# A change to a kernel

A Trainium2 kernel in raw Bass. Each change is traced through the code before it is run; then its result is given, and at the end why.

## The inputs

From the reference program:

~~~python
kernel_name = 'mk_adaln_d1_jaxref_r8_50c447'
~~~

The reference program's inputs, by name, type and shape:

~~~text
L0_attn_x: float32 [8, 256, 128]
L0_attn_W_dq: float32 [32, 128]
L0_attn_W_uq: float32 [128, 32]
L0_attn_W_dkv: float32 [32, 128]
L0_attn_W_uk: float32 [128, 32]
L0_attn_W_uv: float32 [128, 32]
L0_attn_W_o: float32 [128, 128]
L0_ffn_router_w: float32 [128, 8]
L0_ffn_expert_bias: float32 [8]
L0_ffn_w1: float32 [8, 128, 128]
L0_ffn_w2: float32 [8, 128, 128]
L0_ffn_w3: float32 [8, 128, 128]
L0_ffn_sw1: float32 [128, 128]
L0_ffn_sw2: float32 [128, 128]
L0_ffn_sw3: float32 [128, 128]
L0_c: float32 [8, 128]
L0_wmod: float32 [128, 768]
~~~

## The kernel

This version passes the check below. Parts that the changes do not touch are left out, as marked.

~~~python
import concourse.bass as bass
import concourse.mybir as mybir
from contextlib import ExitStack
F32 = mybir.dt.float32
BF16 = mybir.dt.bfloat16
ALU = mybir.AluOpType
ACT = mybir.ActivationFunctionType
AX = mybir.AxisListType
B, T, C = 8, 256, 128
NH, HS = 16, 8
E, X = 8, 9
TI = T // 128
PARTS = 3
ROWS = PARTS * PARTS * HS
MROWS = ROWS + PARTS
SPAN = NH * T
RING = 4
UNITS = 12
GROUPS = NH // 4
SCALE = float(HS) ** -0.5
# ... lines 21 to 37 stand in the diff
def at(b, per, k=0):
    return b * per + k + 1
def wait(eng, sem, value):
    if not (isinstance(value, int) and value <= 0):
        eng.wait_ge(sem, value)
def alone(eng):
    eng.nop(nofuse=True)
def cols(b, width, start=0, n=None):
    return bass.ds(b * width + start, width if n is None else n)
def ring(b, start=0, n=SPAN):
    return bass.ds((b % RING) * SPAN + start, n)
def over_slots(eng, slot):
    for t in range(0, STEADY.start):
        slot(t)
    with eng.Fori(STEADY.start, STEADY.stop) as t:
        slot(t)
# ... lines 54 to 59 stand in the diff
        if step == s and (not isinstance(b, int) or 0 <= b < B):
            yield b, k
def wait_turn(pe, turns, me, b):
    order = list(turns)
    step = turns[me][0]
    found = []
    for name, (at_step, sem, per, k) in turns.items():
        before = step - at_step - (order.index(name) >= order.index(me))
        back = before // STEPS
        if isinstance(b, int):
            back = min(back, B - 1 - b)
            if b + back < 0:
                continue
        found.append((back * STEPS + at_step, order.index(name), back, sem, per, k))
    if found:
        _, _, back, sem, per, k = max(found)
        pe.wait_ge(sem, at(b + back, per, k))
def build(nc, x, W_dq, W_uq, W_dkv, W_uk, W_uv, W_o, router_w, expert_bias,
          w1, w2, w3, sw1, sw2, sw3, c, wmod, out):
    ctx = ExitStack()
    with ctx:
        def sb(name, shape, dt=F32):
            return ctx.enter_context(nc.sbuf_tensor(name, shape, dt))
# ... lines 83 to 85 left out
        ident = sb("ident", [128, 128])
        ident_bf = sb("ident_bf", [128, 128], BF16)
        causal = sb("causal", [128, 4, 128], BF16)
        ones_rows = sb("ones_rows", [PARTS, SPAN], BF16)
        neg_half = sb("neg_half", [128, TI])
        earlier = sb("earlier", [128, E, E])
        wdq = sb("wdq", [32, C]); wuq = sb("wuq", [C, 32]); wdkv = sb("wdkv", [32, C])
        wuk = sb("wuk", [C, 32]); wuv = sb("wuv", [C, 32]); wo = sb("wo", [C, C])
        wuqT = sb("wuqT", [32, C]); woT = sb("woT", [C, C])
        w_qT = sb("w_qT", [C, C]); w_q = sb("w_q", [C, C]); v_eff = sb("v_eff", [32, C])
        k_effT = sb("k_effT", [32, C]); w_kT = sb("w_kT", [C, C]); w_vT = sb("w_vT", [C, C])
        c_sb = sb("c_sb", [B, C]); cT = sb("cT", [C, B]); c_tanh = sb("c_tanh", [C, B])
        c_sig = sb("c_sig", [C, B]); c_silu = sb("c_silu", [C, B]); c_wide = sb("c_wide", [C, B, C])
        wm = sb("wm", [C, 6 * C])
        mod = sb("mod", [C, 4, B])
        gate_att = sb("gate_att", [128, B * C])
        gate_ffn = sb("gate_ffn", [128, B * C])
        router = sb("router", [C, E]); bias = sb("bias", [128, E])
        w_up = sb("w_up", [C, X, 2, C]); w_down = sb("w_down", [C, X, C])
        x_sb = sb("x_sb", [128, B * TI * C]); x2_sb = sb("x2_sb", [128, B * TI * C])
        v_sb = sb("v_sb", [128, B * TI * C])
        q_stack = sb("q_stack", [MROWS, RING * SPAN], BF16)
# ... lines 108 to 119 left out
        mx_rows = sb("mx_rows", [PARTS * NH * TI, 128], BF16)
        probs = sb("probs", [128, 6, 512])
        v_ones = sb("v_ones", [128, TI, NH, 32])
        yT = sb("yT", [128, 2, T])
        y_rec = sb("y_rec", [128, TI, 4]); y = sb("y", [128, TI, NH, HS])
        y_gated = sb("y_gated", [128, TI, C])
        r_max = sb("r_max", [128, TI]); r_in = sb("r_in", [128, TI, E]); r_exp = sb("r_exp", [128, TI, E])
        r_sum = sb("r_sum", [128, TI]); r_rec = sb("r_rec", [128, TI]); score = sb("score", [128, TI, E])
# ... lines 128 to 154 stand in the diff
            sp.dma_start(w_up[:, E, 0, :], sw1).then_inc(S["ld_up"], DMA)
            sp.dma_start(w_up[:, E, 1, :], sw3).then_inc(S["ld_up"], DMA)
            sp.dma_start(w_down[:, 0:E, :], w2.rearrange("e h d -> h e d")).then_inc(S["ld_down"], DMA)
            sp.dma_start(w_down[:, E, :], sw2).then_inc(S["ld_down"], DMA)
            sp.wait_ge(S["k_fill"], 1)
# ... lines 160 to 171 stand in the diff
                                     src.unsqueeze(0).to_broadcast([PARTS, HS, SPAN])).then_inc(S["stacked"], DMA)
# ... lines 173 to 179 stand in the diff
            over_slots(sp, slot)
            sp.wait_ge(S["stored"], B * DMA)
        @block.gpsimd
        def _(pool):
            g = nc.gpsimd
            g.memset(ident[:], 0.0).then_inc(S["k_ident"], 1)
            g.memset(ident_bf[:], 0.0).then_inc(S["k_ident"], 1)
            pool.wait_ge(S["k_ident"], 2)
# ... lines 188 to 194 stand in the diff
            g.memset(v_ones[:], 0.0).then_inc(S["k_rest"], 1)
            pool.wait_ge(S["k_mask"], 1)
            g.affine_select(out=causal[:], in_=causal[:], compare_op=ALU.is_ge, fill=MASKED, base=0,
                            pattern=[[0, 4], [-1, 128]], channel_multiplier=1).then_inc(S["k_mask"], 1)
            pool.wait_ge(S["k_rest"], 3)
            g.affine_select(out=earlier[:], in_=earlier[:], compare_op=ALU.is_gt, fill=0.0, base=0,
                            pattern=[[1, E], [-1, E]], channel_multiplier=0).then_inc(S["k_rest"], 1)
            g.memset(v_ones[:, :, :, HS], 1.0).then_inc(S["k_rest"], 1)
            pool.wait_ge(S["k_rest"], 5)
            def inv_std(n, b):
                pool.wait_ge(S[f"ln{n}_mv"], at(b, 1))
                alone(pool)
                g.tensor_scalar(var_eps[n - 1][:], mean_var[n - 1][:, :, 1], EPS, None, ALU.add)\
                 .then_inc(S[f"ln{n}_ve"], 1)
                pool.wait_ge(S[f"ln{n}_ve"], at(b, 1))
                wait(pool, S[f"ln{n}_norm"], b)
                g.tensor_tensor(rstd[n - 1][:], var_eps[n - 1][:], neg_half[:], ALU.pow)\
                 .then_inc(S[f"ln{n}_rstd"], 1)
# ... lines 213 to 221 left out
            def slot(t):
                for s in range(STEPS):
                    for b, _ in due(t, s, PV - 2):
                        pool.wait_ge(S["v_saved"], at(b, 1))
                        wait(pool, S["pv_ready"], b * GROUPS)
                        alone(pool)
                        g.tensor_copy(v_ones[:, :, :, 0:HS],
                                      v_sb[:, cols(b, TI * C)].rearrange("p (i h d) -> p i h d", i=TI, h=NH))\
# ... lines 230 to 242 stand in the diff
                         .then_inc(S["part3"], 1)
                    for b, _ in due(t, s, M_SPLIT):
                        m = mx[:].rearrange("p h i -> p (h i)")
                        pool.wait_ge(S["s1_max"], at(b, UNITS, UNITS - 1))
                        wait(pool, S["mT_ready"], b)
                        alone(pool)
                        g.tensor_scalar(mx_parts[:, 0], m, -1.0, None, ALU.mult).then_inc(S["m_part1"], 1)
# ... lines 250 to 253 left out
                        g.tensor_scalar(mx_parts[:, 1], mx_rest[:, 0], -1.0, None, ALU.mult)\
                         .then_inc(S["m_part2"], 1)
                        pool.wait_ge(S["m_part2"], at(b, 1))
                        g.tensor_tensor(mx_rest[:, 1], mx_rest[:, 0], mx_parts[:, 1], ALU.add)\
                         .then_inc(S["m_rest2"], 1)
                        pool.wait_ge(S["m_rest2"], at(b, 1))
                        alone(pool)
                        g.tensor_scalar(mx_parts[:, 2], mx_rest[:, 1], -1.0, None, ALU.mult)\
# ... lines 262 to 282 stand in the diff
                if isinstance(b, int) and b == 0 and u == 0:
                    act.wait_ge(S["ga_done"], 4)
                wait(act, S["pv_ready"], at(b, GROUPS, (u - 6) // 3))
                a.activation(probs[:, u % 6, :], P_EXP[u % 2][:], ACT.Exp, scale=SCALE).then_inc(S["s2_exp"], 1)
            def slot(t):
                for s in range(STEPS):
                    for b, u in due(t, s, EXP, UNITS):
                        exps(b, u)
                    for b, n in due(t, s, UP, X):
                        act.wait_ge(S["up_ready"], at(b, X, n))
                        wait(act, S["silued"], at(b, X, n - 2))
                        a.activation(g_tanh[:, n % 2, :], P_UP[n % 2][:, 0:T], ACT.Tanh, scale=0.5)\
                         .then_inc(S["tanhed"], 1)
# ... lines 296 to 314 stand in the diff
                        a.activation(yT[:, g % 2, :], P_BACK[:, 0:T], ACT.Copy).then_inc(S["yT_saved"], 1)
                    for b, _ in due(t, s, X_T):
                        act.wait_ge(S["xT_ready"], at(b, 1))
                        wait(act, S["v_ready"], b)
                        a.activation(hT[:], P_FRONT[:, 0:T], ACT.Identity, bias=mod[:, 0, bass.ds(b, 1)],
                                     scale=mod[:, 1, bass.ds(b, 1)]).then_inc(S["hT_ready"], 1)
                    for b, _ in due(t, s, QK):
# ... lines 322 to 325 left out
                    for b, _ in due(t, s, V):
                        act.wait_ge(S["rest1"], at(b, 1))
                        a.activation(qk_parts[:, :, 1, :], qk_rest[:], ACT.Copy).then_inc(S["part2"], 1)
                    for b, _ in due(t, s, M_T):
                        act.wait_ge(S["mT_ready"], at(b, 1))
                        wait(act, S["m_stacked"], b * DMA)
                        a.activation(mx_rows[:], P_FRONT[0:96, 0:64].bitcast(BF16), ACT.Copy)\
# ... lines 333 to 368 stand in the diff
                    dst = (gate_att if n < 2 else gate_ffn)[:, half * 512:half * 512 + 512]
# ... lines 370 to 380 stand in the diff
                     .then_inc(S["ga_done"], 1)
            def ln_stats(n, b, src):
                wait(dve, S[f"ln{n}_norm"], b)
                alone(dve)
                for i in range(TI):
                    last = v.bn_stats(stats[n - 1][:, i], src[:, cols(b, TI * C, i * C, C)])
                last.then_inc(S[f"ln{n}_stats"], 1)
                dve.wait_ge(S[f"ln{n}_stats"], at(b, 1))
                alone(dve)
                for i in range(TI):
                    last = v.bn_aggr(mean_var[n - 1][:, i], stats[n - 1][:, i])
                last.then_inc(S[f"ln{n}_mv"], 1)
            def ln_norm(n, b, src, used):
                dve.wait_ge(S[f"ln{n}_rstd"], at(b, 1))
                wait(dve, S[used], b)
                for i in range(TI):
                    last = v.tensor_scalar(xn[n - 1][:, i], src[:, cols(b, TI * C, i * C, C)],
# ... lines 398 to 403 stand in the diff
                    wait(dve, S["m_part3"], b)
                if u < 4:
# ... lines 406 to 418 stand in the diff
            def shift_logits(b):
                src = P_BACK[:, 0:TI * E].rearrange("p (i e) -> p i e", i=TI)
                dve.wait_ge(S["r_ready"], at(b, 1))
# ... lines 422 to 428 stand in the diff
                step("r_scored", b, v.tensor_tensor(score[:], r_exp[:],
# ... lines 430 to 435 stand in the diff
                step("r_equal", b, v.tensor_tensor(equal[:], other, own, ALU.is_equal))
# ... lines 437 to 444 stand in the diff
                for s in range(STEPS):
                    for b, u in due(t, s, MAX, UNITS):
                        row_max(b, u)
                    for b, n in due(t, s, HID, X):
                        hidden_of(b, n)
                    for b, n in due(t, s, UP, X):
                        dve.wait_ge(S["tanhed"], at(b, X, n))
                        wait(dve, S["hid_ready"], at(b, X, n - 2))
                        v.scalar_tensor_tensor(act_g[:, n % 2, :], g_tanh[:, n % 2, :], 1.0,
                                               P_UP[n % 2][:, 0:T], ALU.add, ALU.mult)\
                         .then_inc(S["silued"], 1)
                    for b, _ in due(t, s, QK):
# ... lines 457 to 462 left out
                        v.tensor_copy(v_sb[:, cols(b, TI * C)], P_FRONT[:, 0:TI * C]).then_inc(S["v_saved"], 1)
                    for b, g in due(t, s, Y_T, GROUPS, 3):
                        src = P_BACK[:, 0:T].rearrange("p (i h r) -> p i h r", i=TI, h=4)
# ... lines 466 to 474 left out
                    for b, _ in due(t, s, RES):
                        dve.wait_ge(S["y_norm"], at(b, GROUPS, GROUPS - 1))
                        wait(dve, S["x2_ready"], b)
                        v.tensor_tensor(y_gated[:], y[:].rearrange("p i h d -> p i (h d)"),
                                        gate_att[:, cols(b, C)].unsqueeze(1).to_broadcast([128, TI, C]),
                                        ALU.mult).then_inc(S["y_gate"], 1)
                        dve.wait_ge(S["y_gate"], at(b, 1))
                        v.tensor_tensor(x2_sb[:, cols(b, TI * C)], x_sb[:, cols(b, TI * C)],
                                        y_gated[:].rearrange("p i c -> p (i c)"), ALU.add)\
                         .then_inc(S["x2_ready"], 1)
                        dve.wait_ge(S["x2_ready"], at(b, 1))
# ... lines 486 to 510 stand in the diff
        @block.tensor
        def _(pe):
# ... lines 513 to 567 stand in the diff
            def exp_unit(b, u):
                wait(pe, S["s2_exp"], b * UNITS + u - 1)
                if u == 0:
                    pe.wait_ge(S["m_stacked"], b * DMA + DMA)
                    if isinstance(b, int) and b == 0:
                        pe.wait_ge(S["ld_ones"], RING * DMA)
                g, r = divmod(u, 3)
                if r < 2:
                    for j in range(2):
                        h = 4 * g + 2 * r + j
                        last = mm(P_EXP[u % 2][:, j * T:j * T + T], k_stack[:, ring(b, h * T, 128)],
                                  q_stack[:, ring(b, h * T, T)], start=True, stop=True)
                else:
                    for j in range(4):
                        h = 4 * g + j
                        last = mm(P_EXP[u % 2][:, j * 128:j * 128 + 128],
# ... lines 584 to 586 left out
            def probs_v(b, g):
# ... lines 588 to 597 left out
                for j in range(4):
                    unit = probs[:, (3 * g + j // 2) % 6, :]
                    last = mm(P_BACK[32 * j:32 * j + 32, 0:T], v_ones[:, 0, 4 * g + j, :],
                              unit[:, (j % 2) * T:(j % 2) * T + T], start=False, stop=True,
                              skip_group_check=True)
                last.then_inc(S["pv_ready"], 1)
            def y_back(b, g):
                pe.wait_ge(S["yT_saved"], at(b, GROUPS, g))
                wait_turn(pe, back, f"y{g}", b)
                for i in range(TI):
                    last = tr(P_BACK[:, i * 128:i * 128 + 128], yT[:, g % 2, i * 128:i * 128 + 128], ident[:])
                last.then_inc(S["ytr_ready"], 1)
            def slot(t):
                for s in range(STEPS):
                    for b, u in due(t, s, EXP, UNITS):
                        exp_unit(b, u)
                    for b, n in due(t, s, UP, X):
# ... lines 615 to 637 stand in the diff
                        for i in range(TI):
                            last = tr(P_FRONT[:, i * 128:i * 128 + 128], xn[0][:, i, :], ident[:])
# ... lines 640 to 645 stand in the diff
                        wait_turn(pe, front, "v", b)
                        for i in range(TI):
                            last = mm(P_FRONT[:, i * C:i * C + C], hT[:, i * 128:i * 128 + 128], w_vT[:],
                                      start=True, stop=True)
                        last.then_inc(S["v_ready"], 1)
# ... lines 651 to 664 stand in the diff
                    for b, g in due(t, s, Y_T, GROUPS, 3):
                        y_back(b, g)
                    for b, _ in due(t, s, H_T):
                        pe.wait_ge(S["ln2_norm"], at(b, 1))
                        wait_turn(pe, back, "h", b)
                        for i in range(TI):
                            last = tr(P_BACK[:, i * 128:i * 128 + 128], xn[1][:, i, :], ident[:])
                        last.then_inc(S["h2x_ready"], 1)
# ... lines 673 to 678 stand in the diff
                    for b, _ in due(t, s, M_T):
                        pe.wait_ge(S["m_part3"], at(b, 1))
                        wait_turn(pe, front, "m", b)
                        tr(P_FRONT[0:96, 0:64].bitcast(BF16), mx_parts[:].rearrange("p i m -> p (i m)"),
                           ident_bf[:]).then_inc(S["mT_ready"], 1)
                    if isinstance(t, int) and t == 1 and s % 3 == 1:
                        gate_table(s // 3)
            pe.wait_ge(S["k_mask"], 2)
# ... lines 687 to 703 left out
~~~

## The check

Each version is built for the chip and then run in the instruction-level simulator with its race detector on. The run must end, and the outputs must be finite and agree with the reference within bounds. A version can fail by a data race, a semaphore race, a deadlock, NaN or inf, wrong values, a read of memory that it has not written, or a refusal by the build. The simulator fills memory that was never written with NaN and refuses most reads of bytes that still belong to an earlier tile.

## Change 1, to the kernel above

~~~diff
--- before.py
+++ after.py
@@ -21,17 +21,18 @@
 EPS = 1e-5
 MASKED = -1.0e38
 STEPS = 12
-LN1, X_T, QK, V = 0, 2, 3, 4
-MAX = 8
-M_SPLIT, M_T = 20, 22
-EXP = 24
+LN1, LN1_NORM, X_T, QK, V = 0, 1, 3, 4, 5
+MAX = 10
+M_SPLIT, M_T = 22, 24
+EXP = 26
 PV, Y_T = EXP + 4, EXP + 5
 RES = Y_T + 10
-LN2, H_T, ROUTE = RES + 1, RES + 2, RES + 3
-GW = ROUTE + 2
-UP = GW + 1
-HID, DOWN = UP + 1, UP + 2
-OUT = DOWN + X
+LN2, H_T, ROUTE = RES + 1, RES + 3, RES + 4
+SOFTMAX, COMPARE, GATES = ROUTE + 1, ROUTE + 2, ROUTE + 3
+UP = ROUTE
+HID, DOWN, ADD = UP + 1, UP + 2, UP + 3
+OUT = ADD + X
+EARLY = 4
 SLOTS = B + OUT // STEPS
 STEADY = range(OUT // STEPS + 1, B)
 DMA = 16
@@ -54,6 +55,10 @@
     for t in range(STEADY.stop, SLOTS):
         slot(t)
 def due(t, s, first, count=1, every=1):
+    if first <= V and isinstance(t, int) and t < 2:
+        if t == 0 and s in (first, first + EARLY):
+            yield (s - first) // EARLY, 0
+        return
     for k in range(count):
         slots, step = divmod(first + k * every, STEPS)
         b = t - slots
@@ -128,27 +133,32 @@
         biased = sb("biased", [128, TI, E]); above = sb("above", [128, TI, E, E])
         ahead = sb("ahead", [128, TI, E, E])
         equal = sb("equal", [128, TI, E, E]); rank = sb("rank", [128, TI, E]); gates = sb("gates", [128, TI, E])
-        gates_wide = sb("gates_wide", [128, E, T])
         g_sign, g_neg, g_abs = probs[:, 0, :], probs[:, 1, :], probs[:, 2, :]
-        g_tanh = sb("g_tanh", [128, 2, T]); h_gated = sb("h_gated", [C, 2, T]); act_g = sb("act_g", [128, 2, T]); hidden = sb("hidden", [128, 2, T])
-        f_out = sb("f_out", [128, TI, C]); o_sb = sb("o_sb", [128, TI, C])
+        g_tanh = sb("g_tanh", [128, 2, T]); act_g = sb("act_g", [128, 2, T])
+        hidden = sb("hidden", [128, 2, T])
+        f_sum = sb("f_sum", [128, TI, C]); f_out = sb("f_out", [128, TI, C]); o_sb = sb("o_sb", [128, TI, C])
         bank = [ctx.enter_context(nc.psum_tensor(f"bank{i}", [128, 512], F32)) for i in range(8)]
-        P_MAX, P_EXP, P_UP, P_ACC, P_FRONT, P_BACK = bank[0], bank[1:3], bank[3:5], bank[5], bank[6], bank[7]
-        names = """ld_small ld_c ld_x ld_up ld_down ld_ones k_ident k_mask k_rest k_fill
-            t_setup e_setup t_gate e_gate m_tanh m_sig m_silu m_wide gs_step ga_done
+        P_EXP, P_UP, P_ACC, P_FRONT, P_BACK = bank[1:3], bank[3:5], bank[5], bank[6], bank[7]
+        def max_bank(b, u):
+            if isinstance(b, int) and b < N_SPREAD:
+                return bank[(0, 3, 4)[u % 3]], 3
+            return bank[0], 1
+        names = """ld_small ld_c ld_mod ld_route ld_x ld_x0 ld_up ld_down ld_ones k_ident k_mask k_rest k_fill
+            t_setup cT_saved e_setup w_ready t_gate e_gate m_tanh m_sig m_silu m_wide gs_step ga_done
             ln1_stats ln1_mv ln1_ve ln1_rstd ln1_norm xT_ready hT_ready qk_ready part1 rest1 part2 part3
             v_ready v_saved qk_stored stacked s1_ready s1_max m_part1 m_rest1 m_part2 m_rest2 m_part3
             mT_ready mT_saved m_stacked
             v_placed s2_ready s2_exp s2_masked pv_ready yT_saved ytr_ready y_recip y_norm y_gate x2_ready
             ln2_stats ln2_mv ln2_ve ln2_rstd ln2_norm h2x_ready h2T_ready r_ready r_maxed r_shifted r_exped
             r_summed r_inv r_score r_biased r_ahead r_above r_equal r_tied r_counted r_ranked r_scored gates_ready
-            gw_ready gw_saved up_ready tanhed silued hg_ready hid_ready down_ready f_gated o_ready stored"""
+            up_ready tanhed silued hid_ready down_ready added f_gated o_ready stored"""
         S = {n: sem(n) for n in names.split()}
         block = ctx.enter_context(nc.Block())
         N_SETUP = 4
+        N_SPREAD = 3
         @block.sync
         def _(sp):
-            for dst, src in ((wuq, W_uq), (wo, W_o), (wdq, W_dq), (wuk, W_uk), (wuv, W_uv), (wdkv, W_dkv)):
+            for dst, src in ((wuq, W_uq), (wdq, W_dq), (wuk, W_uk), (wdkv, W_dkv)):
                 sp.dma_start(dst[:], src).then_inc(S["ld_small"], DMA)
             sp.dma_start(w_up[:, 0:E, 0, :], w1.rearrange("e d h -> d e h")).then_inc(S["ld_up"], DMA)
             sp.dma_start(w_up[:, 0:E, 1, :], w3.rearrange("e d h -> d e h")).then_inc(S["ld_up"], DMA)
@@ -160,12 +170,14 @@
             for b in range(RING):
                 sp.dma_start(k_stack[ROWS:MROWS, b * SPAN:(b + 1) * SPAN], ones_rows[:, :]).then_inc(S["ld_ones"], DMA)
             def slot(t):
-                for b, _ in due(t, V, V):
+              for s in range(STEPS):
+                for b, _ in due(t, s, V):
                     sp.wait_ge(S["part3"], at(b, 1))
                     sp.dma_start(qk_dram[bass.ds(b, 1)].rearrange("b s i r t -> r (b s i) t"),
                                  qk_parts[:].rearrange("r s i t -> r (s i) t")).then_inc(S["qk_stored"], DMA)
                     sp.wait_ge(S["qk_stored"], b * DMA + DMA)
                     wait(sp, S["s2_ready"], (b - RING + 1) * UNITS)
+                    wait(sp, S["stacked"], b * 4 * DMA)
                     for i in range(PARTS):
                         src = qk_dram[bass.ds(b, 1), 0, i].rearrange("b (d h) t -> (b d) (h t)", d=HS)
                         sp.dma_start(q_stack[24 * i:24 * i + 24, ring(b)],
@@ -173,7 +185,7 @@
                     src = qk_dram[bass.ds(b, 1), 1].rearrange("b i (d h) t -> (b i d) (h t)", d=HS)
                     sp.dma_start(k_stack[0:ROWS, ring(b)],
                                  src.unsqueeze(0).to_broadcast([PARTS, PARTS * HS, SPAN])).then_inc(S["stacked"], DMA)
-                for b, _ in due(t, OUT % STEPS, OUT):
+                for b, _ in due(t, s, OUT):
                     sp.wait_ge(S["o_ready"], at(b, 1))
                     sp.dma_start(out[bass.ds(b, 1)].rearrange("b (i p) c -> p (b i) c", p=128), o_sb[:, :, :])\
                       .then_inc(S["stored"], DMA)
@@ -188,7 +200,6 @@
             for m in (ident, ident_bf):
                 g.affine_select(out=m[:], in_=m[:], compare_op=ALU.not_equal, fill=1.0, base=0,
                                 pattern=[[-1, 128]], channel_multiplier=1).then_inc(S["k_ident"], 1)
-            g.memset(ones_rows[:], 1.0).then_inc(S["k_fill"], 1)
             g.memset(neg_half[:], -0.5).then_inc(S["k_rest"], 1)
             g.memset(causal[:], 0.0).then_inc(S["k_mask"], 1)
             g.memset(earlier[:], 1.0).then_inc(S["k_rest"], 1)
@@ -230,13 +241,19 @@
                          .then_inc(S["v_placed"], 1)
                     for b, u in due(t, s, EXP, UNITS):
                         mask(b, u)
-                    for b, k in due(t, s, UP, E):
-                        pool.wait_ge(S["gw_saved"], at(b, 4, k // 2))
-                        wait(pool, S["up_ready"], at(b, X, k - 1))
-                        g.tensor_tensor(h_gated[:, k % 2, :], h2T[:], gates_wide[:, k, :], ALU.mult)\
-                         .then_inc(S["hg_ready"], 1)
+                    for b, _ in due(t, s, OUT):
+                        pool.wait_ge(S["added"], at(b, X, X - 1))
+                        wait(pool, S["o_ready"], b)
+                        g.tensor_tensor(f_out[:], f_sum[:],
+                                        gate_ffn[:, cols(b, C)].unsqueeze(1).to_broadcast([128, TI, C]),
+                                        ALU.mult).then_inc(S["f_gated"], 1)
+                        pool.wait_ge(S["f_gated"], at(b, 1))
+                        wait(pool, S["stored"], b * DMA)
+                        g.tensor_tensor(o_sb[:].rearrange("p i c -> p (i c)"), f_out[:].rearrange("p i c -> p (i c)"),
+                                        x2_sb[:, cols(b, TI * C)], ALU.add).then_inc(S["o_ready"], 1)
                     for b, _ in due(t, s, LN1):
-                        inv_std(1, b)
+                        if not (isinstance(b, int) and b == 0):
+                            inv_std(1, b)
                     for b, _ in due(t, s, V):
                         pool.wait_ge(S["part2"], at(b, 1))
                         g.tensor_tensor(qk_parts[:, :, 2, :], qk_rest[:], qk_parts[:, :, 1, :], ALU.subtract)\
@@ -262,21 +279,25 @@
                          .then_inc(S["m_part3"], 1)
                     for b, _ in due(t, s, RES):
                         inv_std(2, b)
-            pool.wait_ge(S["ld_c"], 4 * DMA)
+            inv_std(1, 0)
+            g.memset(ones_rows[:], 1.0).then_inc(S["k_fill"], 1)
             over_slots(pool, slot)
         @block.scalar
         def _(act):
             a = nc.scalar
             act.dma_start(c_sb[:], c).then_inc(S["ld_c"], DMA)
-            act.dma_start(wm[:], wmod).then_inc(S["ld_c"], DMA)
+            act.dma_start(wo[:], W_o).then_inc(S["ld_small"], DMA)
+            act.dma_start(wuv[:], W_uv).then_inc(S["ld_small"], DMA)
+            k = B * TI // 4
             for n in range(4):
-                k = B * TI // 4
                 act.dma_start(x_sb[:, n * k * C:(n + 1) * k * C].rearrange("p (i c) -> p i c", c=C),
                               x.rearrange("b (i p) c -> p (b i) c", p=128)[:, n * k:(n + 1) * k, :])\
-                   .then_inc(S["ld_x"], DMA)
-            act.dma_start(router[:], router_w).then_inc(S["ld_c"], DMA)
-            act.dma_start(bias[:], expert_bias.unsqueeze(0).to_broadcast([128, E])).then_inc(S["ld_c"], DMA)
-            act.wait_ge(S["e_setup"], 1)
+                   .then_inc(S["ld_x"] if n else S["ld_x0"], DMA)
+                if n == 0:
+                    act.dma_start(wm[:], wmod).then_inc(S["ld_mod"], DMA)
+            act.dma_start(router[:], router_w).then_inc(S["ld_route"], DMA)
+            act.dma_start(bias[:], expert_bias.unsqueeze(0).to_broadcast([128, E])).then_inc(S["ld_route"], DMA)
+            act.wait_ge(S["cT_saved"], 1)
             a.activation(c_tanh[:], cT[:], ACT.Tanh, scale=0.5).then_inc(S["m_tanh"], 1)
             def exps(b, u):
                 act.wait_ge(S["s2_ready"], at(b, UNITS, u))
@@ -296,19 +317,13 @@
                     for b, _ in due(t, s, H_T):
                         act.wait_ge(S["h2x_ready"], at(b, 1))
                         wait(act, S["up_ready"], b * X)
-                        wait(act, S["hg_ready"], b * E)
+                        wait(act, S["r_ready"], b)
                         a.activation(h2T[:], P_BACK[:, 0:T], ACT.Identity, bias=mod[:, 2, bass.ds(b, 1)],
                                      scale=mod[:, 3, bass.ds(b, 1)]).then_inc(S["h2T_ready"], 1)
                     for b, _ in due(t, s, ROUTE):
                         act.wait_ge(S["r_shifted"], at(b, 1))
                         wait(act, S["r_scored"], b)
                         a.activation(r_exp[:], r_in[:], ACT.Exp).then_inc(S["r_exped"], 1)
-                    for b, p in due(t, s, GW, 4, 2):
-                        act.wait_ge(S["gw_ready"], at(b, 4, p))
-                        wait(act, S["hg_ready"], b * E)
-                        a.activation(gates_wide[:, 2 * p:2 * p + 2, :],
-                                     P_FRONT[:].rearrange("p (e t) -> p e t", e=2), ACT.Copy)\
-                         .then_inc(S["gw_saved"], 1)
                     for b, g in due(t, s, PV, GROUPS, 3):
                         act.wait_ge(S["pv_ready"], at(b, GROUPS, g))
                         wait(act, S["ytr_ready"], at(b, GROUPS, g - 2))
@@ -333,36 +348,11 @@
                          .then_inc(S["mT_saved"], 1)
                         act.wait_ge(S["mT_saved"], at(b, 1))
                         act.dma_start(q_stack[ROWS:MROWS, ring(b)], mx_rows[:, :]).then_inc(S["m_stacked"], DMA)
-            act.wait_ge(S["e_setup"], N_SETUP + 1)
+            act.wait_ge(S["e_setup"], N_SETUP)
             over_slots(act, slot)
         @block.vector
         def _(dve):
             v = nc.vector
-            dve.wait_ge(S["t_setup"], 1)
-            v.tensor_copy(cT[:], bank[0][:, 0:B])
-            v.tensor_copy(wuqT[:], bank[0][0:32, 128:256])
-            v.tensor_copy(woT[:], bank[0][:, 256:384]).then_inc(S["e_setup"], 1)
-            dve.wait_ge(S["t_setup"], 2)
-            v.tensor_copy(w_qT[:].rearrange("c (d h) -> c d h", d=HS),
-                          bank[1][:, 0:128].rearrange("c (h d) -> c d h", h=NH))
-            v.tensor_copy(w_q[:], bank[1][:, 128:256])
-            v.tensor_copy(v_eff[:], bank[1][0:32, 256:384]).then_inc(S["e_setup"], 1)
-            dve.wait_ge(S["t_setup"], 3)
-            v.tensor_copy(k_effT[:], bank[2][0:32, 0:128]).then_inc(S["e_setup"], 1)
-            dve.wait_ge(S["m_tanh"], 1)
-            v.tensor_scalar(c_sig[:], c_tanh[:], 1.0, 0.5, ALU.add, ALU.mult).then_inc(S["m_sig"], 1)
-            dve.wait_ge(S["m_sig"], 1)
-            v.tensor_tensor(c_silu[:], c_sig[:], cT[:], ALU.mult).then_inc(S["m_silu"], 1)
-            dve.wait_ge(S["t_setup"], 4)
-            v.tensor_copy(w_kT[:].rearrange("c (d h) -> c d h", d=HS),
-                          bank[3][:, 0:128].rearrange("c (h d) -> c d h", h=NH))
-            v.tensor_copy(w_vT[:], bank[3][:, 128:256]).then_inc(S["e_setup"], 1)
-            dve.wait_ge(S["m_silu"], 1)
-            v.tensor_copy(c_wide[:], c_silu[:].unsqueeze(2).to_broadcast([C, B, C])).then_inc(S["m_wide"], 1)
-            dve.wait_ge(S["t_setup"], 5)
-            for n, plus in enumerate((0.0, 1.0, 0.0, 1.0)):
-                last = v.tensor_scalar(mod[:, n], bank[4][:, n * B:n * B + B], plus, None, ALU.add)
-            last.then_inc(S["e_setup"], 1)
             def gate_table(which):
                 for n in which:
                     half = n % 2
@@ -370,11 +360,11 @@
                     f = 1.0 if n < 2 else 0.5
                     dve.wait_ge(S["t_gate"], n + 1)
                     wait(dve, S["ga_done"], n)
-                    v.tensor_scalar(g_sign, bank[(3, 4, 5, 7)[n]][:], 0.0, 2.0 * f, ALU.is_ge, ALU.mult)
-                    v.tensor_scalar(g_neg, bank[(3, 4, 5, 7)[n]][:], -1.0, None, ALU.mult)\
+                    v.tensor_scalar(g_sign, bank[(5, 7)[n % 2]][:], 0.0, 2.0 * f, ALU.is_ge, ALU.mult)
+                    v.tensor_scalar(g_neg, bank[(5, 7)[n % 2]][:], -1.0, None, ALU.mult)\
                      .then_inc(S["gs_step"], 1)
                     dve.wait_ge(S["gs_step"], 2 * n + 1)
-                    v.scalar_tensor_tensor(g_abs, g_neg, 0.25, bank[(3, 4, 5, 7)[n]][:], ALU.max, ALU.max)\
+                    v.scalar_tensor_tensor(g_abs, g_neg, 0.25, bank[(5, 7)[n % 2]][:], ALU.max, ALU.max)\
                      .then_inc(S["gs_step"], 1)
                     dve.wait_ge(S["gs_step"], 2 * n + 2)
                     v.scalar_tensor_tensor(dst, g_sign, -f, g_abs, ALU.add, ALU.mult)\
@@ -398,6 +388,32 @@
                                            mean_var[n - 1][:, i, 0:1], rstd[n - 1][:, i:i + 1],
                                            ALU.subtract, ALU.mult)
                 last.then_inc(S[f"ln{n}_norm"], 1)
+            dve.wait_ge(S["ld_x0"], DMA)
+            ln_stats(1, 0, x_sb)
+            dve.wait_ge(S["t_setup"], 1)
+            v.tensor_copy(cT[:], bank[0][:, 0:B]).then_inc(S["cT_saved"], 1)
+            v.tensor_copy(wuqT[:], bank[0][0:32, 128:256])
+            v.tensor_copy(woT[:], bank[0][:, 256:384]).then_inc(S["e_setup"], 1)
+            dve.wait_ge(S["m_tanh"], 1)
+            v.tensor_scalar(c_sig[:], c_tanh[:], 1.0, 0.5, ALU.add, ALU.mult).then_inc(S["m_sig"], 1)
+            dve.wait_ge(S["m_sig"], 1)
+            v.tensor_tensor(c_silu[:], c_sig[:], cT[:], ALU.mult).then_inc(S["m_silu"], 1)
+            dve.wait_ge(S["t_setup"], 2)
+            v.tensor_copy(w_q[:], bank[1][:, 128:256])
+            v.tensor_copy(v_eff[:], bank[1][0:32, 256:384]).then_inc(S["e_setup"], 1)
+            v.tensor_copy(w_qT[:].rearrange("c (d h) -> c d h", d=HS),
+                          bank[1][:, 0:128].rearrange("c (h d) -> c d h", h=NH)).then_inc(S["w_ready"], 1)
+            dve.wait_ge(S["t_setup"], 3)
+            v.tensor_copy(k_effT[:], bank[2][0:32, 0:128]).then_inc(S["e_setup"], 1)
+            ln_norm(1, 0, x_sb, "xT_ready")
+            dve.wait_ge(S["t_setup"], 4)
+            for n, plus in enumerate((0.0, 1.0, 0.0, 1.0)):
+                last = v.tensor_scalar(mod[:, n], bank[4][:, n * B:n * B + B], plus, None, ALU.add)
+            last.then_inc(S["e_setup"], 1)
+            dve.wait_ge(S["t_setup"], 5)
+            v.tensor_copy(w_kT[:].rearrange("c (d h) -> c d h", d=HS),
+                          bank[3][:, 0:128].rearrange("c (h d) -> c d h", h=NH))
+            v.tensor_copy(w_vT[:], bank[3][:, 128:256]).then_inc(S["w_ready"], 1)
             def row_max(b, u):
                 dve.wait_ge(S["s1_ready"], at(b, UNITS, u))
                 if u == 0:
@@ -406,13 +422,28 @@
                     dst, n = mx[:, 4 * u:4 * u + 4, 0], 4
                 else:
                     dst, n = mx[:, 2 * (u - 4):2 * (u - 4) + 2, 1], 2
-                v.tensor_reduce(dst, P_MAX[:].rearrange("p (h k) -> p h k", h=n), AX.X, ALU.max)\
+                v.tensor_reduce(dst, max_bank(b, u)[0][:].rearrange("p (h k) -> p h k", h=n), AX.X, ALU.max)\
                  .then_inc(S["s1_max"], 1)
             def hidden_of(b, n):
                 dve.wait_ge(S["silued"], at(b, X, n))
                 wait(dve, S["down_ready"], at(b, X, n - 2))
                 v.tensor_tensor(hidden[:, n % 2, :], P_UP[n % 2][:, T:2 * T], act_g[:, n % 2, :], ALU.mult)\
                  .then_inc(S["hid_ready"], 1)
+            def add_expert(b, n):
+                e = (n - 1) % X
+                dve.wait_ge(S["down_ready"], at(b, X, n))
+                half = P_ACC[:, (n % 2) * T:(n % 2) * T + T].rearrange("p (i c) -> p i c", i=TI)
+                if n == 0:
+                    wait(dve, S["f_gated"], b)
+                    last = v.tensor_copy(f_sum[:], half)
+                else:
+                    dve.wait_ge(S["added"], at(b, X, n - 1))
+                    if n == 1:
+                        dve.wait_ge(S["gates_ready"], at(b, 1))
+                    for i in range(TI):
+                        last = v.scalar_tensor_tensor(f_sum[:, i], half[:, i], gates[:, i, e:e + 1], f_sum[:, i],
+                                                      ALU.mult, ALU.add)
+                last.then_inc(S["added"], 1)
             def step(sem_name, b, instruction):
                 instruction.then_inc(S[sem_name], 1)
                 dve.wait_ge(S[sem_name], at(b, 1))
@@ -422,7 +453,7 @@
                 step("r_maxed", b, v.tensor_reduce(r_max[:], src, AX.X, ALU.max))
                 v.tensor_tensor(r_in[:], src, r_max[:].unsqueeze(2).to_broadcast([128, TI, E]),
                                 ALU.subtract).then_inc(S["r_shifted"], 1)
-            def choose(b):
+            def softmax(b):
                 dve.wait_ge(S["r_exped"], at(b, 1))
                 step("r_summed", b, v.tensor_reduce(r_sum[:], r_exp[:], AX.X, ALU.add))
                 step("r_inv", b, v.reciprocal(r_rec[:], r_sum[:]))
@@ -430,6 +461,7 @@
                                                     r_rec[:].unsqueeze(2).to_broadcast([128, TI, E]), ALU.mult))
                 step("r_biased", b, v.tensor_tensor(biased[:], score[:],
                                                     bias[:].unsqueeze(1).to_broadcast([128, TI, E]), ALU.add))
+            def compare(b):
                 other = biased[:].unsqueeze(2).to_broadcast([128, TI, E, E])
                 own = biased[:].unsqueeze(3).to_broadcast([128, TI, E, E])
                 v.tensor_tensor(above[:], other, own, ALU.is_gt).then_inc(S["r_above"], 1)
@@ -437,8 +469,9 @@
                 step("r_tied", b, v.tensor_tensor(equal[:], equal[:],
                                                   earlier[:].unsqueeze(1).to_broadcast([128, TI, E, E]), ALU.mult))
                 step("r_counted", b, v.tensor_tensor(above[:], above[:], equal[:], ALU.add))
+            def choose(b):
                 step("r_ranked", b, v.tensor_reduce(rank[:], above[:], AX.X, ALU.add))
-                wait(dve, S["gw_ready"], b * 4)
+                wait(dve, S["added"], b * X)
                 v.scalar_tensor_tensor(gates[:], rank[:], 1.5, score[:], ALU.is_lt, ALU.mult)\
                  .then_inc(S["gates_ready"], 1)
             def slot(t):
@@ -486,25 +519,26 @@
                         ln_stats(2, b, x2_sb)
                     for b, _ in due(t, s, LN2):
                         ln_norm(2, b, x2_sb, "h2x_ready")
+                    for b, n in due(t, s, ADD, X):
+                        add_expert(b, n)
                     for b, _ in due(t, s, ROUTE):
                         shift_logits(b)
-                    for b, _ in due(t, s, ROUTE + 1):
+                    for b, _ in due(t, s, SOFTMAX):
+                        softmax(b)
+                    for b, _ in due(t, s, COMPARE):
+                        compare(b)
+                    for b, _ in due(t, s, GATES):
                         choose(b)
                     for b, _ in due(t, s, LN1):
-                        dve.wait_ge(S["ld_x"], 4 * DMA)
-                        ln_stats(1, b, x_sb)
-                    for b, _ in due(t, s, LN1 + 1):
-                        ln_norm(1, b, x_sb, "xT_ready")
-                    for b, _ in due(t, s, OUT):
-                        dve.wait_ge(S["down_ready"], at(b, X, X - 1))
-                        wait(dve, S["o_ready"], b)
-                        v.tensor_tensor(f_out[:], P_ACC[:, 0:TI * C].rearrange("p (i c) -> p i c", i=TI),
-                                        gate_ffn[:, cols(b, C)].unsqueeze(1).to_broadcast([128, TI, C]),
-                                        ALU.mult).then_inc(S["f_gated"], 1)
-                        dve.wait_ge(S["f_gated"], at(b, 1))
-                        wait(dve, S["stored"], b * DMA)
-                        v.tensor_tensor(o_sb[:].rearrange("p i c -> p (i c)"), f_out[:].rearrange("p i c -> p (i c)"),
-                                        x2_sb[:, cols(b, TI * C)], ALU.add).then_inc(S["o_ready"], 1)
+                        if not (isinstance(b, int) and b == 0):
+                            dve.wait_ge(S["ld_x"], 3 * DMA)
+                            ln_stats(1, b, x_sb)
+                    for b, _ in due(t, s, LN1_NORM):
+                        if not (isinstance(b, int) and b == 0):
+                            ln_norm(1, b, x_sb, "xT_ready")
+                    if isinstance(t, int) and t == 0 and s == V + 1:
+                        v.tensor_copy(c_wide[:], c_silu[:].unsqueeze(2).to_broadcast([C, B, C]))\
+                         .then_inc(S["m_wide"], 1)
                     if isinstance(t, int) and t == 1 and s % 3 == 1:
                         gate_table([s // 3])
             over_slots(dve, slot)
@@ -513,55 +547,56 @@
             mm, tr = nc.tensor.matmul, nc.tensor.transpose
             pe.wait_ge(S["k_ident"], 4)
             pe.wait_ge(S["ld_small"], 6 * DMA)
-            pe.wait_ge(S["ld_c"], 4 * DMA)
+            pe.wait_ge(S["ld_c"], DMA)
             tr(bank[0][:, 0:B], c_sb[:], ident[0:B, 0:B])
             tr(bank[0][0:32, 128:256], wuq[:], ident[:])
             tr(bank[0][:, 256:384], wo[:], ident[:]).then_inc(S["t_setup"], 1)
             pe.wait_ge(S["e_setup"], 1)
-            mm(bank[1][:, 0:128], wdq[:], wuqT[:], start=True, stop=True)
             mm(bank[1][:, 128:256], wuqT[:], wdq[:], start=True, stop=True)
-            mm(bank[1][0:32, 256:384], wuv[:], woT[:], start=True, stop=True).then_inc(S["t_setup"], 1)
+            mm(bank[1][0:32, 256:384], wuv[:], woT[:], start=True, stop=True)
+            mm(bank[1][:, 0:128], wdq[:], wuqT[:], start=True, stop=True).then_inc(S["t_setup"], 1)
             pe.wait_ge(S["e_setup"], 2)
             mm(bank[2][0:32, 0:128], wuk[:], w_q[:], start=True, stop=True).then_inc(S["t_setup"], 1)
+            pe.wait_ge(S["m_silu"], 1)
+            pe.wait_ge(S["ld_mod"], DMA)
+            for n, s in enumerate((0, 1, 3, 4)):
+                last = mm(bank[4][:, n * B:n * B + B], wm[:, s * C:(s + 1) * C], c_silu[:], start=True, stop=True)
+            last.then_inc(S["t_setup"], 1)
             pe.wait_ge(S["e_setup"], 3)
             mm(bank[3][:, 0:128], wdkv[:], k_effT[:], start=True, stop=True)
             mm(bank[3][:, 128:256], wdkv[:], v_eff[:], start=True, stop=True).then_inc(S["t_setup"], 1)
-            pe.wait_ge(S["m_silu"], 1)
-            for n, s in enumerate((0, 1, 3, 4)):
-                last = mm(bank[4][:, n * B:n * B + B], wm[:, s * C:(s + 1) * C], c_silu[:], start=True, stop=True)
-            last.then_inc(S["t_setup"], 1)
-            pe.wait_ge(S["e_setup"], N_SETUP + 1)
             def gate_table(n):
                 pe.wait_ge(S["m_wide"], 1)
+                wait(pe, S["ga_done"], n - 1)
                 s = 2 if n < 2 else 5
                 for k in range(4):
-                    last = mm(bank[(3, 4, 5, 7)[n]][:, k * C:(k + 1) * C], c_wide[:, 4 * (n % 2) + k, :],
+                    last = mm(bank[(5, 7)[n % 2]][:, k * C:(k + 1) * C], c_wide[:, 4 * (n % 2) + k, :],
                               wm[:, s * C:(s + 1) * C], start=True, stop=True)
                 last.then_inc(S["t_gate"], 1)
-            front = {**{f"gates{p}": (GW + 2 * p, S["gw_saved"], 4, p) for p in range(4)},
-                     "x": (X_T, S["hT_ready"], 1, 0), "qk": (QK, S["rest1"], 1, 0), "v": (V, S["v_saved"], 1, 0),
+            front = {"x": (X_T, S["hT_ready"], 1, 0), "qk": (QK, S["rest1"], 1, 0), "v": (V, S["v_saved"], 1, 0),
                      "m": (M_T, S["mT_saved"], 1, 0)}
             back = {**{f"pv{g}": (PV + 3 * g, S["yT_saved"], GROUPS, g) for g in range(GROUPS)},
                     **{f"y{g}": (Y_T + 3 * g, S["y_norm"], GROUPS, g) for g in range(GROUPS)},
                     "h": (H_T, S["h2T_ready"], 1, 0), "logits": (ROUTE, S["r_shifted"], 1, 0)}
             def max_unit(b, u):
-                wait(pe, S["s1_max"], b * UNITS + u)
+                place, banks = max_bank(b, u)
+                wait(pe, S["s1_max"], b * UNITS + u + 1 - banks)
                 if u == 0:
                     pe.wait_ge(S["stacked"], b * 4 * DMA + 4 * DMA)
                 if u < 4:
-                    mm(P_MAX[:], ident_bf[:], causal[:].rearrange("p h k -> p (h k)"), start=True, stop=False,
+                    mm(place[:], ident_bf[:], causal[:].rearrange("p h k -> p (h k)"), start=True, stop=False,
                        skip_group_check=True)
                     for j in range(4):
                         h = 4 * u + j
-                        last = mm(P_MAX[:, j * 128:j * 128 + 128], q_stack[0:ROWS, ring(b, h * T, 128)],
+                        last = mm(place[:, j * 128:j * 128 + 128], q_stack[0:ROWS, ring(b, h * T, 128)],
                                   k_stack[0:ROWS, ring(b, h * T, 128)], start=False, stop=(j == 3),
                                   skip_group_check=True)
                 else:
-                    mm(P_MAX[:].rearrange("p (h k) -> p h k", h=2)[:, :, 128:256], ident_bf[:], causal[:, 0:2, :],
+                    mm(place[:].rearrange("p (h k) -> p h k", h=2)[:, :, 128:256], ident_bf[:], causal[:, 0:2, :],
                        start=True, stop=False, skip_group_check=True)
                     for j in range(2):
                         h = 2 * (u - 4) + j
-                        last = mm(P_MAX[:, j * T:j * T + T], q_stack[0:ROWS, ring(b, h * T + 128, 128)],
+                        last = mm(place[:, j * T:j * T + T], q_stack[0:ROWS, ring(b, h * T + 128, 128)],
                                   k_stack[0:ROWS, ring(b, h * T, T)], start=False, stop=(j == 1),
                                   skip_group_check=True)
                 last.then_inc(S["s1_ready"], 1)
@@ -615,23 +650,16 @@
                         e = (n - 1) % X
                         if isinstance(b, int) and b == 0:
                             pe.wait_ge(S["ld_up"], 4 * DMA)
+                            if n < 2:
+                                pe.wait_ge(S["s1_max"], N_SPREAD * UNITS - 1 + n)
+                        pe.wait_ge(S["h2T_ready"], at(b, 1))
                         wait(pe, S["hid_ready"], at(b, X, n - 2))
-                        mm(P_UP[n % 2][:, 0:T], w_up[:, e, 0, :], h2T[:], start=True, stop=True)
-                        if n:
-                            pe.wait_ge(S["hg_ready"], at(b, E, n - 1))
-                        mm(P_UP[n % 2][:, T:2 * T], w_up[:, e, 1, :], h_gated[:, (n - 1) % 2, :] if n else h2T[:],
-                           start=True, stop=True).then_inc(S["up_ready"], 1)
+                        for w in range(2):
+                            last = mm(P_UP[n % 2][:, w * T:(w + 1) * T], w_up[:, e, w, :], h2T[:],
+                                      start=True, stop=True)
+                        last.then_inc(S["up_ready"], 1)
                     for b, u in due(t, s, MAX, UNITS):
                         max_unit(b, u)
-                    for b, p in due(t, s, GW, 4, 2):
-                        pe.wait_ge(S["gates_ready"], at(b, 1))
-                        wait_turn(pe, front, f"gates{p}", b)
-                        for k in range(2):
-                            for i in range(TI):
-                                last = tr(P_FRONT[:, k * T + i * 128:k * T + i * 128 + 128],
-                                          gates[:, i, 2 * p + k:2 * p + k + 1].to_broadcast([128, 128]),
-                                          ident[:])
-                        last.then_inc(S["gw_ready"], 1)
                     for b, _ in due(t, s, X_T):
                         pe.wait_ge(S["ln1_norm"], at(b, 1))
                         wait_turn(pe, front, "x", b)
@@ -640,6 +668,8 @@
                         last.then_inc(S["xT_ready"], 1)
                     for b, _ in due(t, s, QK):
                         pe.wait_ge(S["hT_ready"], at(b, 1))
+                        if isinstance(b, int) and b == 0:
+                            pe.wait_ge(S["w_ready"], 2)
                         mm(P_FRONT[:, 0:T], w_qT[:], hT[:], start=True, stop=True)
                         mm(P_FRONT[:, T:2 * T], w_kT[:], hT[:], start=True, stop=True).then_inc(S["qk_ready"], 1)
                     for b, _ in due(t, s, V):
@@ -651,14 +681,14 @@
                     for b, n in due(t, s, DOWN, X):
                         e = (n - 1) % X
                         pe.wait_ge(S["hid_ready"], at(b, X, n))
-                        if n == 0:
-                            wait(pe, S["f_gated"], b)
-                            if isinstance(b, int) and b == 0:
-                                pe.wait_ge(S["ld_down"], 2 * DMA)
+                        wait(pe, S["added"], at(b, X, n - 2))
+                        if isinstance(b, int) and b == 0 and n == 0:
+                            pe.wait_ge(S["ld_down"], 2 * DMA)
+                            pe.wait_ge(S["ga_done"], 4)
                         for i in range(TI):
-                            last = mm(P_ACC[:, i * C:i * C + C], hidden[:, n % 2, i * 128:i * 128 + 128],
-                                      w_down[:, e, :], start=(n == 0 and i == 0), stop=(n == X - 1),
-                                      skip_group_check=True)
+                            last = mm(P_ACC[:, (n % 2) * T + i * C:(n % 2) * T + i * C + C],
+                                      hidden[:, n % 2, i * 128:i * 128 + 128], w_down[:, e, :],
+                                      start=True, stop=True)
                         last.then_inc(S["down_ready"], 1)
                     for b, g in due(t, s, PV, GROUPS, 3):
                         probs_v(b, g)
@@ -673,6 +703,8 @@
                     for b, _ in due(t, s, ROUTE):
                         pe.wait_ge(S["h2T_ready"], at(b, 1))
                         for i in range(TI):
+                            if isinstance(b, int) and b == 0 and i == 0:
+                                pe.wait_ge(S["ld_route"], 2 * DMA)
                             last = mm(P_BACK[:, i * E:i * E + E], h2T[:, i * 128:i * 128 + 128], router[:],
                                       start=True, stop=True)
                         last.then_inc(S["r_ready"], 1)
~~~

### Trace

1. Hunks in order.
- Constants: LN1..V = 0,1,3,4,5; MAX 10; M_SPLIT/M_T 22/24; EXP 26; PV 30; Y_T 31; RES 41; LN2 42; H_T 44; ROUTE and UP 45; SOFTMAX/COMPARE/GATES 46/47/48; HID 46, DOWN 47, ADD 48, OUT 57. STEADY is range(5, 8), SLOTS is 12.
- `due`: early batches 0 and 1 in slot 0, four steps apart.
- Buffers: `gates_wide` and `h_gated` go, `f_sum` comes; `max_bank` spreads over banks 0, 3, 4.
- sync: two fewer small loads, per-step slots, a `stacked` wait.
- Pool: gets the OUT arithmetic; `inv_std(1, 0)` and `k_fill` move.
- Scalar: loads split over `ld_x0`, `ld_mod`, `ld_route`; GW goes.
- Vector: setup reordered, `add_expert`, softmax/compare/choose split, `c_wide` moved.
- Tensor: setup reordered, gate tables in banks 5 and 7, the `gates{p}` turns removed, UP uses h2T twice, DOWN writes halves of P_ACC.

2. Setup counts. `e_setup` is raised by woT, v_eff, k_effT and mod, so 4 = N_SETUP. `t_setup` is raised in the order bank 0, bank 1, bank 2, bank 4, bank 3, and Vector waits 1, 2, 3, 4 (mod), 5 (w_kT). `ld_small` has four sync and two scalar loads, 6*DMA. `w_ready` reaches 2, and PE waits 2 before QK of b=0. The removed `dve.wait_ge(S["m_silu"], 1)` before `c_wide` is replaced through `t_setup` 4, which PE raises after waiting on `m_silu`.

3. Early batches. At t=0, LN1 runs at s=0,4, X_T at 3,7, QK at 4,8, V at 5,9; t=1 yields none; t=2 yields b=2. Does `wait_turn` still name the previous P_FRONT user? For x of b=1: v gives (3-5-1)//12 = -1, v of b=0, key -7, the maximum. For m of b=0: v gives 19//12 = 1, v of b=1, which ran in slot 0. Both are right. x_sb for b=0,1 is the `ld_x0` quarter; later batches wait `ld_x` at 3*DMA.

4. Spread max banks. Unit u of b=2 runs at absolute step 24+10+u, so u=10 (bank 3) at 44 and u=11 (bank 4) at 45. UP of b=0 starts at 45 and its n=0 waits `N_SPREAD * UNITS - 1 + n` = 35, meaning u=10 is reduced. n=1 at 46 waits 36, meaning u=11. From b=3 only bank 0 is used, after 36 reductions. Neither a race nor a cycle appears. Banks 3 and 4 held setup results, but PE saw `w_ready` 2 and, through `hT_ready`, `e_setup` 4.

5. Gate tables. n=2 reuses bank 5 after `ga_done` 1, n=3 reuses bank 7 after 2. DOWN of b=0 waits `ga_done` 4, and Pool reads gate_ffn after `added`, which follows that. P_BACK is first used by PV in slot 2, after `exps` u=0 waits `ga_done` 4. Covered.

6. P_BACK turns with the new constants. Modulo 12, PV falls on 6, 9, 0, 3; Y_T on 7, 10, 1, 4; H_T on 8; ROUTE on 9. So `pv1` (33) and `logits` (45) share step 9. Before the change PV was 4, 7, 10, 1, H_T 5 and ROUTE 6, with nothing between h and logits.
- PE issue order within a step is EXP, UP, MAX, X_T, QK, V, DOWN, PV, Y_T, H_T, ROUTE. At t=3, s=9: `probs_v(1, 1)` writes P_BACK[:, 0:256], then ROUTE of b=0 runs.
- Does ROUTE wait for that result to be saved? It has only `pe.wait_ge(S["h2T_ready"], at(b, 1))` and, for b=0, `ld_route`. The whole ROUTE block is printed and contains no `wait_turn`. `h2T_ready` of b=0 says nothing about `yT_saved` of b=1.
- So `mm(P_BACK[:, i * E:i * E + E], ..., start=True` overwrites columns 0 to 15 on all 128 partitions.

7. Could Scalar have copied pv1 first? Scalar's order is EXP, UP, H_T, ROUTE, PV. Its ROUTE does `act.wait_ge(S["r_shifted"], at(b, 1))`; Vector raises that after `r_ready`, which PE raises after the logits. Only then does `a.activation(yT[:, g % 2, :], P_BACK[:, 0:T], ACT.Copy)` run. The copy therefore always takes router logits in columns 0..15. Since the chain orders this copy behind the overwrite, these accesses themselves give wrong data, not a race. The Trainium skill's page "PSUM — Partial Sum Buffer" says a first matmul of a group clears the bits and overwrites, so nothing of the old columns survives.

8. Size. Tokens 0..15 of heads 4..7 get logits both as values and as the softmax sum that `y_recip` inverts. This recurs for b=1..7 (t=3..9). At t=10 there is no b=8. The gate magnitude is at least 0.25, so the residual path shows it. The quotients are finite for ordinary logits. No deadlock follows: y1 at step 10 waits `yT_saved` and `r_shifted`, both reached.

9. P_ACC halves. DOWN n waits `added` at n-2, so PE may write one half of bank 5 while Vector's `add_expert` n-1 reads the other half. The bytes are disjoint, but the same PSUM page says concurrent accesses of two engines to one bank and quadrant collide even at disjoint columns. This is a second, schedule-dependent fault. Values are otherwise safe: each matmul has start=True and stop=True, and no group stays open.

10. Gates and output. `gates_ready` comes at step 48, and ADD n=1 at 49 waits for it; `choose` waits `added` b*X. f_sum reuse waits `f_gated` b; o_sb waits `stored`. Expert n uses e=(n-1)%9: n=0 is the shared one, added ungated. Every name here has a writer. `h2T` is rewritten only after `up_ready` b*X and `r_ready` b. Softmax waits `r_exped`, raised by Scalar one step earlier, with no cycle.

11. Weighing. The P_BACK overwrite happens on every schedule, from b=1 on, and leaves finite wrong attention outputs. The P_ACC bank sharing could be reported as a conflict if overlap by bank is checked, but it depends on timing. The forecast is wrong values, with a bank conflict as the main alternative.

Verdict before the run: it gives wrong values (chance of passing: 6 in 100).

### Result

The version failed with a data race.

~~~text
PsumBankConflict: PSUM bank conflict (core 0): DVE READ(bank5) and the earlier PE WRITE(bank5) both use PSUM bank 5, partitions 0-31, and nothing orders them: the earlier instruction is PE instruction #338 and engine DVE is only synchronized with PE instructions through #336.
Prior Instruction I-3252 :  PE Matmult out=[dt.float32@bank5_set+384:[[512, 128], [1, 128]]] in=[dt.float32@w_down_set:[[1152, 128], [1, 128]], dt.float32@hidden_set+384:[[512, 128], [1, 128]]] start_tensor_calc=True stop_tensor_calc=True tile_size=(128, 128) tile_position=(0, 0)  update:S[down_ready]++1
Current Instruction I-1717 : DVE TensorCopy wait:S[down_ready]>=1 out=[dt.float32@f_sum_set:[[256, 128], [1, 256]]] in=[dt.float32@bank5_set:[[512, 128], [1, 256]]]  update:S[added]++1
~~~

## Trying a fix

Step 9 found it: PE #338 (`bank5`+384, half 1) follows DOWN 0, while DVE's TensorCopy, waiting `down_ready` 1, reads half 0 of bank 5. DOWN must wait `added` n-1, with ADD ahead of anything needing later PE work. Step 6's P_BACK overwrite is mended too.

~~~diff
--- before.py
+++ after.py
@@ -321,12 +321,12 @@
                         a.activation(h2T[:], P_BACK[:, 0:T], ACT.Identity, bias=mod[:, 2, bass.ds(b, 1)],
                                      scale=mod[:, 3, bass.ds(b, 1)]).then_inc(S["h2T_ready"], 1)
+                    for b, g in due(t, s, PV, GROUPS, 3):
+                        act.wait_ge(S["pv_ready"], at(b, GROUPS, g))
+                        wait(act, S["ytr_ready"], at(b, GROUPS, g - 2))
+                        a.activation(yT[:, g % 2, :], P_BACK[:, 0:T], ACT.Copy).then_inc(S["yT_saved"], 1)
                     for b, _ in due(t, s, ROUTE):
                         act.wait_ge(S["r_shifted"], at(b, 1))
                         wait(act, S["r_scored"], b)
                         a.activation(r_exp[:], r_in[:], ACT.Exp).then_inc(S["r_exped"], 1)
-                    for b, g in due(t, s, PV, GROUPS, 3):
-                        act.wait_ge(S["pv_ready"], at(b, GROUPS, g))
-                        wait(act, S["ytr_ready"], at(b, GROUPS, g - 2))
-                        a.activation(yT[:, g % 2, :], P_BACK[:, 0:T], ACT.Copy).then_inc(S["yT_saved"], 1)
                     for b, _ in due(t, s, X_T):
                         act.wait_ge(S["xT_ready"], at(b, 1))
@@ -477,4 +477,6 @@
             def slot(t):
                 for s in range(STEPS):
+                    for b, n in due(t, s, ADD, X):
+                        add_expert(b, n)
                     for b, u in due(t, s, MAX, UNITS):
                         row_max(b, u)
@@ -520,6 +522,4 @@
                     for b, _ in due(t, s, LN2):
                         ln_norm(2, b, x2_sb, "h2x_ready")
-                    for b, n in due(t, s, ADD, X):
-                        add_expert(b, n)
                     for b, _ in due(t, s, ROUTE):
                         shift_logits(b)
@@ -682,5 +682,5 @@
                         e = (n - 1) % X
                         pe.wait_ge(S["hid_ready"], at(b, X, n))
-                        wait(pe, S["added"], at(b, X, n - 2))
+                        wait(pe, S["added"], at(b, X, n - 1))
                         if isinstance(b, int) and b == 0 and n == 0:
                             pe.wait_ge(S["ld_down"], 2 * DMA)
@@ -703,4 +703,5 @@
                     for b, _ in due(t, s, ROUTE):
                         pe.wait_ge(S["h2T_ready"], at(b, 1))
+                        wait_turn(pe, back, "logits", b)
                         for i in range(TI):
                             if isinstance(b, int) and b == 0 and i == 0:
~~~

Each DOWN now follows the previous half's read, and ADD, first in its Vector step, needs only earlier PE work. The logits wait for `yT_saved` of `pv1`; Scalar's ROUTE now comes after PV, so that wait cannot close a cycle, and `y1` still waits for `r_shifted`. The risk is a further bank conflict or deadlock resting on left-out lines, which the first fault hid. No space total or semaphore count changes, so a pass is more likely than not. Chance of passing: 77 in 100.

The patched version passed the check.

The pass confirms that ordering DOWN n behind `added` n-1, with ADD first in Vector's step, closes the bank 5 conflict and runs without deadlock; it was not run on a chip. That cures the fault. It gives up the overlap of a DOWN write with the read of the previous half, so the two halves no longer serve a purpose. The logits `wait_turn` and Scalar's later ROUTE follow from printed order, but no run tested them alone.

## Why change 1 failed

The rule that decides the case is the PSUM page's: the unit that two engines must keep apart is one bank and quadrant, even at disjoint columns. Before the change Vector read P_ACC only after all nine `down_ready`, and the next n=0 waited for `f_gated`.

The second fault's rule: a result in a shared bank must be saved before a later `start=True` write to its columns. The logits had `h` directly before them, whose save `h2T_ready` they awaited; the new constants put `pv1` between.

On a chip, overlap raises `PSUM_COLLISION` (status 1004) and readers mostly get wrong data, so harm is real when the timing overlaps.

The trace in hindsight. The forecast was wrong. Step 9 found the pair, the bank and the page's rule, but called it "schedule-dependent", and step 11 ranked it second because "it depends on timing". The check runs with a race detector, and the message's test is that "nothing orders them". Working `at(b, X, n - 2)` for b=0, n=1 gives 0, a wait that is dropped. The `hid_ready` that DOWN 1 does wait for is raised in Vector's step 47, before ADD 0 in step 48, so it does not order the pair either.

The ranking also left out the order of report. The P_BACK overwrite of steps 6 to 8 falls at t=3, s=9, before ADD at t=4, s=0, but finite wrong values are only compared with the reference after the run, which the conflict stops.

That second fault follows from the printed order, and its wrong values were not seen in a run of their own.

To carry over. When a change double-buffers a PSUM result inside one bank and quadrant, check that a semaphore orders every PE write against the other engine's read of either half, starting with the first trips where a lagged wait computes to 0. Count an unordered pair as certain for the race detector, ahead of wrong values compared at the end.
